# A change to a kernel

A Trainium2 kernel in raw Bass. Each change is traced through the code before it is run; then its result is given, and at the end why.

## The kernel

This version passes the check below.

~~~python
import concourse.bass as bass
from concourse import mybir
from contextlib import ExitStack
def adaln_rnn_moe_kernel(nc, x, cond, wx, wh, b, norm_scale, wg, bg, w1, b1, w2, b2, out):
    F32 = mybir.dt.float32
    F32R = mybir.dt.float32r
    U32 = mybir.dt.uint32
    ALU = mybir.AluOpType
    ACT = mybir.ActivationFunctionType
    AX = mybir.AxisListType
    N, T, D = x.shape
    E, H, I2 = w1.shape
    P = 128
    W = 512
    K = 4
    LIMIT, EPS = 7.0, 1e-05
    TL = P // N
    NT = N * T // P
    NG = 4
    EG = E // NG
    NP = E // 2
    HI, LO, HI2 = 0, 32, 64
    CHUNKS = [2, 2, 4]
    NC = len(CHUNKS)
    TILE0 = [sum(CHUNKS[:c]) for c in range(NC + 1)]
    EXPERTS = [W // (n * P) for n in CHUNKS]
    UNIT0 = [sum(E // r for r in EXPERTS[:c]) for c in range(NC + 1)]
    NU = UNIT0[NC]
    WARM, WARM_START = 128, 9
    LAG = 3
    SUM_DEPTH = 5
    GROUP0 = list(range(CHUNKS[0])) + list(range(CHUNKS[0], NT + 1, 2))
    X_SPLIT = 5
    W1_SHARED = 4
    XW_TILES = W // P
    NQ = NT // 2
    PW = 2 * P
    STEP_SLOTS = 2
    W1_AT = 2
    HEAD = TL * CHUNKS[0]
    STATS = [None] + [(TL * 2 * (q + 1) - 1 - HEAD) // STEP_SLOTS + 1 for q in range(1, NQ)]
    RSTD, GATES, GATES_T = [[None] + [v + k for v in STATS[1:]] for k in (1, 3, 4)]
    ROWS_OUT = [UNIT0[c + 1] + LAG + 3 for c in range(NC - 1)] + [None]
    ctx = ExitStack()
    with ctx:
        def sb(name, shape, dt=F32):
            return ctx.enter_context(nc.sbuf_tensor(name, shape, dt))
        def pb(name):
            return ctx.enter_context(nc.psum_tensor(name, [P, W], F32))
        def sem(name):
            return ctx.enter_context(nc.semaphore(name))
        rows = sb("rows", [N + 2, D])
        wx_sb = sb("wx_sb", [D, H])
        wh_sb = sb("wh_sb", [H, H])
        x_sb = sb("x_sb", [N, T, D])
        b1_sb = sb("b1_sb", [E, I2])
        wg_sb = sb("wg_sb", [H, E])
        bg_sb = sb("bg_sb", [P, E])
        b2_sb = sb("b2_sb", [HI2 + E, H])
        w1_sb = sb("w1_sb", [H, E, I2])
        w2_sb = sb("w2_sb", [P, E, H])
        warm = sb("warm", [P, WARM], mybir.dt.bfloat16)
        ident = sb("ident", [P, P])
        zeros = sb("zeros", [P, P])
        ones = sb("ones", [P, 1])
        neg_half = sb("neg_half", [P, 1])
        euler = sb("euler", [P, 2, K - 1])
        limit_col = sb("limit_col", [P, 1])
        iota_e = sb("iota_e", [P, E])
        pair_id = sb("pair_id", [P, E])
        select = sb("select", [P, E, P], F32R)
        wg_scaled = sb("wg_scaled", [H, E])
        b_col = sb("b_col", [P, 2])
        lim_b1a = sb("lim_b1a", [P, E])
        one_b1b = sb("one_b1b", [P, E])
        b2_hi = sb("b2_hi", [HI2 + E, H], F32R)
        b2_rows = sb("b2_rows", [P, H], F32R)
        w1_hi = sb("w1_hi", [H, E, 2, P], F32R)
        w1_lo = sb("w1_lo", [H, E, 2, P], F32R)
        w2_hi = sb("w2_hi", [P, E, H], F32R)
        w2_lo = sb("w2_lo", [P, E, H], F32R)
        xT = sb("xT", [D, NT * P])
        hT = sb("hT", [H, (T + 1) * N])
        xh = sb("xh", [H, NT * P])
        sq = sb("sq", [H, NT * P])
        xn = sb("xn", [H, NT * P])
        xn_hi = sb("xn_hi", [H, NT * P], F32R)
        xn_lo = sb("xn_lo", [H, NT * P], F32R)
        meansq = sb("meansq", [P, NT])
        rstd = sb("rstd", [P, NT])
        raw = sb("raw", [P, NT, E])
        logits = sb("logits", [P, NT, E])
        top = sb("top", [P, NT, 8])
        top_i = sb("top_i", [P, NT, 8], U32)
        top_f = sb("top_f", [P, NT, K])
        diff = sb("diff", [P, NT, K])
        expo = sb("expo", [P, NT, K])
        den = sb("den", [P, NT])
        inv = sb("inv", [P, NT])
        hot = sb("hot", [P, NT, E, K])
        gate_sum = sb("gate_sum", [P, NT, E])
        gates = sb("gates", [P, NT, E])
        gate_parts = sb("gate_parts", [P, NT, P], F32R)
        gT = sb("gT", [P, NT * P], F32R)
        relu_a = sb("relu_a", [P, 2, W])
        swish = sb("swish", [P, 3, W])
        lin = sb("lin", [P, 2, W])
        act = sb("act", [P, 2, W])
        actg = sb("actg", [P, 3, W])
        act_hi = sb("act_hi", [P, SUM_DEPTH, W], F32R)
        act_lo = sb("act_lo", [P, SUM_DEPTH, W], F32R)
        yT = sb("yT", [P, NT * P])
        y_sb = sb("y_sb", [P, NT, D])
        psA = [pb("psA0"), pb("psA1")]
        psB = [pb("psB0"), pb("psB1")]
        psG, psY, psR, psM = pb("psG"), pb("psY"), pb("psR"), pb("psM")
        rows_loaded = sem("rows_loaded")
        x0_loaded = sem("x0_loaded")
        x_loaded = sem("x_loaded")
        wx_loaded = sem("wx_loaded")
        wh_loaded = sem("wh_loaded")
        b1_loaded = sem("b1_loaded")
        wg_loaded = sem("wg_loaded")
        bg_loaded = sem("bg_loaded")
        b2_loaded = sem("b2_loaded")
        w1_loaded = [sem(f"w1_loaded{g}") for g in range(NG)]
        w2_loaded = [sem(f"w2_loaded{g}") for g in range(NG)]
        warm_ready = sem("warm_ready")
        ident_ready = sem("ident_ready")
        consts_ready = sem("consts_ready")
        x_t = sem("x_t")
        xT_ready = sem("xT_ready")
        wg_ready = sem("wg_ready")
        b2_rows_ready = sem("b2_rows_ready")
        select_ready = sem("select_ready")
        w1_ready = sem("w1_ready")
        w1_half_ready = sem("w1_half_ready")
        w1_hi_ready = sem("w1_hi_ready")
        w2_hi_ready = sem("w2_hi_ready")
        w2_ready = sem("w2_ready")
        m_mm = sem("m_mm")
        raw_mm = sem("raw_mm")
        raw_read = sem("raw_read")
        m_read = sem("m_read")
        step_mm = sem("step_mm")
        step_done = sem("step_done")
        sq_ready = sem("sq_ready")
        xh_ready = sem("xh_ready")
        rstd_ready = sem("rstd_ready")
        xn_hi_ready = sem("xn_hi_ready")
        xn_ready = sem("xn_ready")
        top_ready = sem("top_ready")
        index_ready = sem("index_ready")
        hot_ready = sem("hot_ready")
        parts_ready = sem("parts_ready")
        a_mm = sem("a_mm")
        b_mm = sem("b_mm")
        g_mm = sem("g_mm")
        y_mm = sem("y_mm")
        relu_done = sem("relu_done")
        swish_done = sem("swish_done")
        lin_done = sem("lin_done")
        act_done = sem("act_done")
        actg_done = sem("actg_done")
        hi_done = sem("hi_done")
        lo_done = sem("lo_done")
        last_lo_done = sem("last_lo_done")
        yT_ready = sem("yT_ready")
        out_mm = sem("out_mm")
        rows_ready = sem("rows_ready")
        stored = sem("stored")
        dve_chain = sem("dve_chain")
        pool_chain = sem("pool_chain")
        block = ctx.enter_context(nc.Block())
        out_v = out.rearrange("n (j s) d -> s n j d", s=TL)
        w1_v = w1.rearrange("e h i -> h e i")
        w2_v = w2.rearrange("e i h -> i e h")
        def cols(c):
            return slice(TILE0[c] * P, TILE0[c + 1] * P)
        def tiles(c):
            return slice(TILE0[c], TILE0[c + 1])
        def group_tiles(g):
            return range(GROUP0[g], GROUP0[g + 1])
        def group_cols(g, at=0):
            return slice(at + GROUP0[g] * P, at + GROUP0[g + 1] * P)
        def last_group(c):
            return GROUP0.index(TILE0[c + 1]) - 1
        def pair_tiles(q):
            return range(2 * q, 2 * q + 2)
        def pair_group(q):
            return GROUP0.index(2 * q + 2) - 1
        def first_pair(c):
            return TILE0[c] // 2
        def unit(u):
            c = max(k for k in range(NC) if UNIT0[k] <= u)
            return c, (u - UNIT0[c]) * EXPERTS[c], EXPERTS[c]
        def part(c, k):
            return slice(k * CHUNKS[c] * P, (k + 1) * CHUNKS[c] * P)
        def width(u):
            c, e0, r = unit(u)
            return r * CHUNKS[c] * P
        def pieces(u):
            h = W // 2
            return [slice(0, h), slice(h, W)] if u == NU - 1 else [slice(0, width(u))]
        def gate_bank(u):
            return psM if u == NU - 1 else psG
        def steps_at(u, slot):
            t = HEAD + STEP_SLOTS * u + slot
            return [t] if slot < STEP_SLOTS and t < T else []
        def step_psum(t):
            if t < TL:
                return psY[:, t * N:(t + 1) * N]
            k = t % (TL * XW_TILES)
            return psR[:, k * N:(k + 1) * N]
        def at(table, v):
            return [k for k, w in enumerate(table) if w is not None and w == v]
        def psM_turn(what):
            order = ["rows", "b1"] + [(k, g) for g in range(last_group(0) + 1) for k in ("stats", "rstd")]
            order.append(("gates", 0))
            later = []
            for q in range(1, NQ):
                g = pair_group(q)
                later += [(STATS[q], 1, ("stats", g)), (RSTD[q], 2, ("rstd", g)), (GATES_T[q], 3, ("gates", q))]
            later += [(ROWS_OUT[c], 4, ("out", c)) for c in range(NC - 1)]
            order += [k[2] for k in sorted(later, key=lambda k: k[:2])]
            return order.index(what) + 1
        @block.sync
        def _(sp):
            sp.dma_start(rows[0:N, :], cond).then_inc(rows_loaded, 16)
            sp.dma_start(x_sb[:, 0:TL, :], x[:, 0:TL, :]).then_inc(x0_loaded, 16)
            sp.dma_start(wx_sb[:, :], wx).then_inc(wx_loaded, 16)
            sp.dma_start(rows[N:N + 1, :], b.rearrange("(a n) -> a n", a=1)).then_inc(rows_loaded, 16)
            sp.dma_start(rows[N + 1:N + 2, :], norm_scale.rearrange("(a n) -> a n", a=1)).then_inc(rows_loaded, 16)
            sp.dma_start(x_sb[:, TL:T, :], x[:, TL:T, :]).then_inc(x_loaded, 16)
            sp.dma_start(wg_sb[:, :], wg).then_inc(wg_loaded, 16)
            for g in range(NG):
                ge = slice(g * EG, (g + 1) * EG)
                sp.dma_start(w1_sb[:, ge, :], w1_v[:, ge, :]).then_inc(w1_loaded[g], 16)
                if g == 0:
                    sp.dma_start(b1_sb[:, :], b1).then_inc(b1_loaded, 16)
                if g == 1:
                    sp.dma_start(bg_sb[:, :], bg.partition_broadcast(P)).then_inc(bg_loaded, 16)
                sp.dma_start(w2_sb[:, ge, :], w2_v[:, ge, :]).then_inc(w2_loaded[g], 16)
            for r in (HI, LO, HI2):
                sp.dma_start(b2_sb[r:r + E, :], b2).then_inc(b2_loaded, 16)
            for c in range(NC):
                if c < NC - 1:
                    sp.wait_ge(m_read, psM_turn(("out", c)))
                else:
                    sp.wait_ge(rows_ready, 2)
                for s in range(TL):
                    sp.dma_start(out_v[s][:, tiles(c), :], y_sb[s * N:(s + 1) * N, tiles(c), :]).then_inc(stored, 16)
            sp.wait_ge(stored, 16 * TL * NC)
        @block.gpsimd
        def _(pool):
            chain = [0]
            def link(ins):
                chain[0] += 1
                ins.then_inc(pool_chain, 1)
                pool.wait_ge(pool_chain, chain[0])
            pool.dma_start(wh_sb[:, :], wh).then_inc(wh_loaded, 16)
            link(nc.gpsimd.memset(zeros[:, :], 0.0))
            nc.gpsimd.affine_select(out=ident[:, :], in_=zeros[:, :], compare_op=ALU.not_equal, fill=1.0, base=0,
                                    pattern=[[-1, P]], channel_multiplier=1).then_inc(ident_ready, 1)
            nc.gpsimd.memset(ones[:, :], 1.0)
            nc.gpsimd.memset(neg_half[:, :], -0.5)
            nc.gpsimd.memset(euler[:, :, :], 2.718281828459045)
            nc.gpsimd.memset(limit_col[:, :], LIMIT)
            nc.gpsimd.memset(expo[:, :, 0:1], 1.0)
            nc.gpsimd.iota(iota_e[:, :], pattern=[[1, E]], base=0, channel_multiplier=0,
                           allow_small_or_imprecise_dtypes=True)
            nc.gpsimd.memset(gate_parts[:, :, :].bitcast(F32), 0.0).then_inc(consts_ready, 1)
            pool.wait_ge(consts_ready, 1)
            def power_rstd(g):
                ts = group_tiles(g)
                pool.wait_ge(m_read, psM_turn(("stats", g)))
                nc.gpsimd.tensor_tensor(rstd[:, ts.start:ts.stop], meansq[:, ts.start:ts.stop],
                                        neg_half[:, :].to_broadcast([P, len(ts)]), ALU.pow).then_inc(rstd_ready, 1)
            def power_expo(q):
                tq = slice(2 * q, 2 * q + 2)
                pool.wait_ge(top_ready, q + 1)
                chain[0] += 1
                nc.gpsimd.tensor_tensor(expo[:, tq, 1:K], euler[:, :, :], diff[:, tq, 1:K],
                                        ALU.pow).then_inc(pool_chain, 1)
            def place_expo(q):
                pool.wait_ge(pool_chain, chain[0])
                pool.wait_ge(index_ready, q + 1)
                for j in pair_tiles(q):
                    last = nc.gpsimd.tensor_tensor(hot[:, j, :, :], hot[:, j, :, :],
                                                   expo[:, j:j + 1, :].to_broadcast([P, E, K]), ALU.mult)
                last.then_inc(hot_ready, 1)
            def xn_low(g):
                pool.wait_ge(xn_hi_ready, g - CHUNKS[0] + 1)
                nc.gpsimd.tensor_tensor(xn_lo[:, group_cols(g)], xn[:, group_cols(g)],
                                        xn_hi[:, group_cols(g)].bitcast(F32), ALU.subtract).then_inc(xn_ready, 1)
            def w2_low(p):
                pool.wait_ge(w2_hi_ready, p + 1)
                pe_ = slice(2 * p, 2 * p + 2)
                nc.gpsimd.tensor_tensor(w2_lo[:, pe_, :], w2_sb[:, pe_, :], w2_hi[:, pe_, :].bitcast(F32),
                                        ALU.subtract).then_inc(w2_ready, 1)
            def w1_low(p):
                pool.wait_ge(w1_hi_ready, 2 * p + 2)
                pe_ = slice(2 * p, 2 * p + 2)
                nc.gpsimd.tensor_tensor(w1_lo[:, pe_, 1, :], w1_sb[:, pe_, 1::2], w1_hi[:, pe_, 1, :].bitcast(F32),
                                        ALU.subtract).then_inc(w1_half_ready, 1)
            def add_residuals(q):
                qc = slice(q * PW, (q + 1) * PW)
                pool.wait_ge(step_done, 2 * TL * (q + 1))
                pool.wait_ge(xT_ready, 3)
                nc.gpsimd.tensor_tensor(xh[:, qc], xT[:, qc], hT[:, N + q * PW:N + (q + 1) * PW],
                                        ALU.add).then_inc(xh_ready, 1)
            power_rstd(0)
            power_rstd(1)
            w2_low(0)
            power_expo(0)
            place_expo(0)
            w2_low(1)
            w2_low(2)
            for v in range(NU + 1):
                for q in at(RSTD, v - 1):
                    xn_low(pair_group(q))
                    place_expo(q)
                if 1 <= v <= NU - 1:
                    u = v - 1
                    pool.wait_ge(hi_done, u + 1)
                    if u >= SUM_DEPTH:
                        pool.wait_ge(y_mm, u - SUM_DEPTH + 1)
                    w = width(u)
                    nc.gpsimd.tensor_tensor(act_lo[:, u % SUM_DEPTH, 0:w], actg[:, u % 3, 0:w],
                                            act_hi[:, u % SUM_DEPTH, 0:w].bitcast(F32),
                                            ALU.subtract).then_inc(lo_done, 1)
                for q in at(STATS, v):
                    power_rstd(pair_group(q))
                if W1_SHARED <= v + 3 < NP:
                    w1_low(v + 3)
                if v + 3 < NP:
                    w2_low(v + 3)
                for q in at(RSTD, v):
                    power_expo(q)
                for q in at(GATES, v):
                    if q == 1:
                        add_residuals(0)
                    add_residuals(q)
        @block.scalar
        def _(acte):
            acte.wait_ge(ident_ready, 1)
            nc.scalar.activation(act[:, 0, 0:1], zeros[:, 0:1], ACT.Gelu_apprx_sigmoid)
            def tanh(t):
                acte.wait_ge(step_mm, t + 1)
                nc.scalar.activation(hT[:, (t + 1) * N:(t + 2) * N], step_psum(t), ACT.Tanh,
                                     bias=b_col[:, 0:1]).then_inc(step_done, 1)
            def w1_high(k):
                p, a = k // 2, k % 2
                pe_ = slice(2 * p, 2 * p + 2)
                acte.wait_ge(w1_loaded[2 * p // EG], 16)
                nc.scalar.activation(w1_hi[:, pe_, a, :], w1_sb[:, pe_, a::2], ACT.Copy).then_inc(w1_hi_ready, 1)
            def w2_high(p):
                pe_ = slice(2 * p, 2 * p + 2)
                acte.wait_ge(w2_loaded[2 * p // EG], 16)
                nc.scalar.activation(w2_hi[:, pe_, :], w2_sb[:, pe_, :], ACT.Copy).then_inc(w2_hi_ready, 1)
            def square(g):
                acte.wait_ge(step_done, TL * GROUP0[g + 1])
                nc.scalar.activation(sq[:, group_cols(g)], hT[:, group_cols(g, N)], ACT.Square).then_inc(sq_ready, 1)
            def copy_gates(q):
                m = psM_turn(("gates", q))
                acte.wait_ge(m_mm, m)
                nc.scalar.activation(gT[:, q * PW:(q + 1) * PW], psM[:, 0:PW], ACT.Copy).then_inc(m_read, 1)
            def copy_rows(c):
                m = psM_turn(("out", c))
                acte.wait_ge(m_mm, m)
                nc.scalar.activation(y_sb[:, tiles(c), :].rearrange("p j d -> p (j d)"), psM[:, 0:CHUNKS[c] * P],
                                     ACT.Copy).then_inc(m_read, 1)
            def act_high(u):
                if u >= SUM_DEPTH:
                    acte.wait_ge(y_mm, u - SUM_DEPTH + 1)
                for k, o in enumerate(pieces(u)):
                    acte.wait_ge(actg_done, u + 1 + k)
                    nc.scalar.activation(act_hi[:, u % SUM_DEPTH, o], actg[:, u % 3, o],
                                         ACT.Copy).then_inc(hi_done, 1)
            acte.wait_ge(m_read, psM_turn("rows"))
            for t in range(HEAD):
                tanh(t)
                if t == TL:
                    square(0)
                elif t == HEAD - 1:
                    square(1)
                elif W1_AT <= t:
                    w1_high(t - W1_AT - (t > TL))
            acte.wait_ge(consts_ready, 1)
            for k in range(HEAD - W1_AT - 2, 2 * NP):
                w1_high(k)
                if k >= 2 * NP - 3:
                    w2_high(k - 2 * NP + 3)
            for u in range(NU):
                for q in at(GATES_T, u - 1):
                    copy_gates(q)
                for c in at(ROWS_OUT, u - 1):
                    copy_rows(c)
                c, e0, r = unit(u)
                if u == 0:
                    acte.wait_ge(m_read, psM_turn("b1"))
                acte.wait_ge(a_mm, u + 1)
                if u >= 2:
                    acte.wait_ge(swish_done, u - 1)
                for k in range(r):
                    if k == 1:
                        for t in steps_at(u, 0):
                            tanh(t)
                    o = part(c, k)
                    last = nc.scalar.activation(relu_a[:, u % 2, o], psA[u % 2][:, o], ACT.Relu, scale=-1.0,
                                                bias=lim_b1a[:, e0 + k:e0 + k + 1])
                last.then_inc(relu_done, 1)
                acte.wait_ge(relu_done, u + 1)
                if u >= 3:
                    acte.wait_ge(act_done, u - 2)
                w = width(u)
                nc.scalar.activation(swish[:, u % 3, 0:w], relu_a[:, u % 2, 0:w], ACT.Gelu_apprx_sigmoid, scale=-1.0,
                                     bias=limit_col[:, :]).then_inc(swish_done, 1)
                for t in steps_at(u, 1):
                    tanh(t)
                for q in at(STATS, u + 1):
                    square(pair_group(q))
                if u >= 1:
                    act_high(u - 1)
                if u + 3 < NP:
                    w2_high(u + 3)
            act_high(NU - 1)
            acte.wait_ge(out_mm, 1)
            nc.scalar.activation(y_sb[:, NT - 4:NT - 2, :].rearrange("p j d -> p (j d)"), psA[0][:, 0:PW],
                                 ACT.Copy).then_inc(rows_ready, 1)
        @block.vector
        def _(dve):
            chain = [0]
            def link(ins):
                chain[0] += 1
                ins.then_inc(dve_chain, 1)
                dve.wait_ge(dve_chain, chain[0])
            def stats(g):
                ts = group_tiles(g)
                n = len(ts)
                dve.wait_ge(m_mm, psM_turn(("stats", g)))
                mean = nc.vector.tensor_scalar(meansq[:, ts.start:ts.stop], psM[:, 0:n], 1.0 / H, EPS, ALU.mult,
                                               ALU.add)
                if g < CHUNKS[0]:
                    mean.then_inc(m_read, 1)
                else:
                    copy_raw(ts, psM).then_inc(m_read, 1)
            def copy_raw(ts, bank):
                return nc.vector.tensor_copy(raw[:, ts.start:ts.stop, :], bank[:, 16:16 + len(ts) * E]
                                             .rearrange("p (j e) -> p j e", e=E))
            def normalise(g):
                m = psM_turn(("rstd", g))
                dve.wait_ge(m_mm, m)
                nc.vector.scalar_tensor_tensor(xn[:, group_cols(g)], hT[:, group_cols(g, N)], b_col[:, 1:2],
                                               psM[:, 0:len(group_tiles(g)) * P], ALU.mult, ALU.mult).then_inc(m_read, 1)
                dve.wait_ge(m_read, m)
                hi = nc.vector.tensor_copy(xn_hi[:, group_cols(g)], xn[:, group_cols(g)])
                if g >= CHUNKS[0]:
                    hi.then_inc(xn_hi_ready, 1)
                    return
                link(hi)
                nc.vector.tensor_tensor(xn_lo[:, group_cols(g)], xn[:, group_cols(g)],
                                        xn_hi[:, group_cols(g)].bitcast(F32), ALU.subtract).then_inc(xn_ready, 1)
            def mark(ins):
                chain[0] += 1
                ins.then_inc(dve_chain, 1)
            def settled():
                dve.wait_ge(dve_chain, chain[0])
            def route_logits(q):
                dve.wait_ge(rstd_ready, pair_group(q) + 1)
                for j in pair_tiles(q):
                    last = nc.vector.scalar_tensor_tensor(logits[:, j, :], raw[:, j, :], rstd[:, j:j + 1], bg_sb[:, :],
                                                          ALU.mult, ALU.add)
                mark(last)
            def route_top(q):
                settled()
                for j in pair_tiles(q):
                    last = nc.vector.max(top[:, j, :], logits[:, j, :])
                mark(last)
            def route_index(q):
                settled()
                ts = slice(2 * q, 2 * q + 2)
                nc.vector.tensor_tensor(diff[:, ts, :], top[:, ts, 0:K], top[:, ts, 0:1].to_broadcast([P, 2, K]),
                                        ALU.subtract).then_inc(top_ready, 1)
                for j in pair_tiles(q):
                    last = nc.vector.max_index(top_i[:, j, :], top[:, j, :], logits[:, j, :])
                mark(last)
            def route_float(q):
                settled()
                mark(nc.vector.tensor_copy(top_f[:, 2 * q:2 * q + 2, :], top_i[:, 2 * q:2 * q + 2, 0:K]))
            def route_hot(q):
                settled()
                for j in pair_tiles(q):
                    last = nc.vector.tensor_tensor(
                        hot[:, j, :, :], iota_e[:, :].rearrange("p (e o) -> p e o", o=1).to_broadcast([P, E, K]),
                        top_f[:, j:j + 1, :].to_broadcast([P, E, K]), ALU.is_equal)
                last.then_inc(index_ready, 1)
            def gates_sum(q):
                dve.wait_ge(hot_ready, q + 1)
                ts = slice(2 * q, 2 * q + 2)
                nc.vector.tensor_reduce(gate_sum[:, ts, :], hot[:, ts, :, :], AX.X, ALU.add)
                mark(nc.vector.tensor_reduce(den[:, ts], expo[:, ts, :], AX.X, ALU.add))
            def gates_inverse(q):
                settled()
                mark(nc.vector.reciprocal(inv[:, 2 * q:2 * q + 2], den[:, 2 * q:2 * q + 2]))
            def gates_scale(q):
                settled()
                ts = slice(2 * q, 2 * q + 2)
                mark(nc.vector.tensor_tensor(
                    gates[:, ts, :], gate_sum[:, ts, :],
                    inv[:, ts].rearrange("p (j o) -> p j o", o=1).to_broadcast([P, 2, E]), ALU.mult))
            def gates_high(q):
                settled()
                ts = slice(2 * q, 2 * q + 2)
                mark(nc.vector.tensor_copy(
                    gate_parts[:, ts, :].rearrange("p j (a e) -> p j a e", a=P // HI2)[:, :, :, 0:E],
                    gates[:, ts, :].rearrange("p j (o e) -> p j o e", o=1).to_broadcast([P, 2, P // HI2, E])))
            def gates_low(q):
                settled()
                ts = slice(2 * q, 2 * q + 2)
                nc.vector.tensor_tensor(gate_parts[:, ts, LO:LO + E], gates[:, ts, :],
                                        gate_parts[:, ts, HI:HI + E].bitcast(F32),
                                        ALU.subtract).then_inc(parts_ready, 1)
            def copy_gates(q):
                m = psM_turn(("gates", q))
                dve.wait_ge(m_mm, m)
                nc.vector.tensor_copy(gT[:, q * PW:(q + 1) * PW], psM[:, 0:PW]).then_inc(m_read, 1)
            def w1_low(p):
                pe_ = slice(2 * p, 2 * p + 2)
                for a in range(2 if p < W1_SHARED else 1):
                    dve.wait_ge(w1_hi_ready, 2 * p + a + 1)
                    last = nc.vector.tensor_tensor(w1_lo[:, pe_, a, :], w1_sb[:, pe_, a::2],
                                                   w1_hi[:, pe_, a, :].bitcast(F32), ALU.subtract)
                last.then_inc(w1_ready, 1)
            def round_b2():
                dve.wait_ge(b2_loaded, 48)
                link(nc.vector.tensor_copy(b2_hi[HI2:HI2 + E, :], b2_sb[HI2:HI2 + E, :]))
                nc.vector.tensor_copy(b2_rows[HI:HI + E, :], b2_sb[HI:HI + E, :])
                nc.vector.tensor_copy(b2_rows[LO:LO + E, :], b2_sb[LO:LO + E, :])
                nc.vector.tensor_tensor(b2_rows[HI2:HI2 + E, :], b2_sb[HI2:HI2 + E, :],
                                        b2_hi[HI2:HI2 + E, :].bitcast(F32), ALU.subtract).then_inc(b2_rows_ready, 1)
            def add_h(c):
                dve.wait_ge(y_mm, UNIT0[c + 1])
                dve.wait_ge(xh_ready, first_pair(c + 1))
                nc.vector.tensor_tensor(yT[:, cols(c)], xh[:, cols(c)], psY[:, 0:CHUNKS[c] * P],
                                        ALU.add).then_inc(yT_ready, 1)
            nc.vector.memset(warm[:, :], 0.0).then_inc(warm_ready, 1)
            nc.vector.memset(b2_rows[:, :].bitcast(F32), 0.0)
            dve.wait_ge(m_mm, psM_turn("rows"))
            nc.vector.tensor_copy(hT[:, 0:N], psM[:, 0:N])
            nc.vector.tensor_copy(b_col[:, :], psM[:, N:N + 2]).then_inc(m_read, 1)
            dve.wait_ge(x_t, 1)
            nc.vector.tensor_copy(xT[:, 0:P], psB[0][:, 0:P]).then_inc(xT_ready, 1)
            dve.wait_ge(m_read, psM_turn("rows"))
            dve.wait_ge(wg_loaded, 16)
            nc.vector.tensor_scalar(wg_scaled[:, :], wg_sb[:, :], b_col[:, 1:2], None, ALU.mult).then_inc(wg_ready, 1)
            dve.wait_ge(x_t, 2)
            nc.vector.tensor_copy(xT[:, P:4 * P], psB[1][:, 0:3 * P]).then_inc(xT_ready, 1)
            dve.wait_ge(ident_ready, 1)
            link(nc.vector.tensor_tensor(pair_id[:, :], ident[:, HI:HI + E], ident[:, LO:LO + E], ALU.add))
            nc.vector.tensor_copy(select[:, :, :], pair_id[:, :].rearrange("p (e o) -> p e o", o=1)
                                  .to_broadcast([P, E, P])).then_inc(select_ready, 1)
            dve.wait_ge(m_mm, psM_turn("b1"))
            nc.vector.tensor_scalar(lim_b1a[:, :], psM[:, 0:E], -1.0, LIMIT, ALU.mult, ALU.add)
            nc.vector.tensor_scalar(one_b1b[:, :], psM[:, E:2 * E], 1.0, None, ALU.add).then_inc(m_read, 1)
            w1_low(0)
            stats(0)
            w1_low(1)
            normalise(0)
            stats(1)
            dve.wait_ge(raw_mm, 1)
            copy_raw(pair_tiles(0), psB[0]).then_inc(raw_read, 1)
            round_b2()
            dve.wait_ge(consts_ready, 1)
            dve.wait_ge(bg_loaded, 16)
            normalise(1)
            route_logits(0)
            route_top(0)
            route_index(0)
            route_float(0)
            route_hot(0)
            w1_low(2)
            dve.wait_ge(x_t, 3)
            nc.vector.tensor_copy(xT[:, 4 * P:NT * P], psG[:, 0:(NT - 4) * P]).then_inc(xT_ready, 1)
            gates_sum(0)
            gates_inverse(0)
            gates_scale(0)
            gates_high(0)
            gates_low(0)
            for v in range(NU + 1):
                for c in range(NC - 1):
                    if v == UNIT0[c + 1] + LAG:
                        add_h(c)
                for q in at(RSTD, v - 1):
                    normalise(pair_group(q))
                for q in at(GATES_T, v):
                    gates_low(q)
                if v < NU:
                    c, e0, r = unit(v)
                    dve.wait_ge(b_mm, v + 1)
                    for k in range(r):
                        o = part(c, k)
                        last = nc.vector.tensor_scalar(lin[:, v % 2, o], psB[v % 2][:, o],
                                                       one_b1b[:, e0 + k:e0 + k + 1], LIMIT + 1.0, ALU.add, ALU.min)
                    last.then_inc(lin_done, 1)
                for q in at(STATS, v):
                    stats(pair_group(q))
                for q in at(RSTD, v):
                    route_logits(q)
                for q in at(RSTD, v - 1):
                    route_float(q)
                for q in at(GATES, v):
                    gates_sum(q)
                if 1 <= v <= NU:
                    u = v - 1
                    dve.wait_ge(g_mm, u + 1)
                    dve.wait_ge(act_done, u + 1)
                    if u >= 3:
                        dve.wait_ge(lo_done, u - 2)
                    for o in pieces(u):
                        nc.vector.tensor_tensor(actg[:, u % 3, o], act[:, u % 2, o], gate_bank(u)[:, o],
                                                ALU.mult).then_inc(actg_done, 1)
                for q in at(RSTD, v):
                    route_top(q)
                for q in at(RSTD, v - 1):
                    route_hot(q)
                for q in at(GATES, v):
                    gates_inverse(q)
                if v < NU:
                    dve.wait_ge(lin_done, v + 1)
                    dve.wait_ge(swish_done, v + 1)
                    w = width(v)
                    nc.vector.scalar_tensor_tensor(act[:, v % 2, 0:w], lin[:, v % 2, 0:w], 1.0 - LIMIT,
                                                   swish[:, v % 3, 0:w], ALU.max, ALU.mult).then_inc(act_done, 1)
                if v + 3 < NP:
                    w1_low(v + 3)
                if v == 0:
                    copy_gates(0)
                for q in at(RSTD, v):
                    route_index(q)
                for q in at(GATES, v):
                    gates_scale(q)
                    gates_high(q)
                if v == NU:
                    u = v - 1
                    for k, o in enumerate(pieces(u)):
                        dve.wait_ge(hi_done, u + 1 + k)
                        nc.vector.tensor_tensor(act_lo[:, u % SUM_DEPTH, o], actg[:, u % 3, o],
                                                act_hi[:, u % SUM_DEPTH, o].bitcast(F32),
                                                ALU.subtract).then_inc(last_lo_done, 1)
            dve.wait_ge(y_mm, NU)
            dve.wait_ge(xh_ready, NQ)
            for k in range(2):
                o = slice((NT - 4 + 2 * k) * P, (NT - 2 + 2 * k) * P)
                nc.vector.tensor_tensor(yT[:, o], xh[:, o], psY[:, k * PW:(k + 1) * PW], ALU.add).then_inc(yT_ready, 1)
            dve.wait_ge(out_mm, 2)
            nc.vector.tensor_copy(y_sb[:, NT - 2:NT, :], psA[1][:, 0:PW].rearrange("p (j d) -> p j d", d=D)
                                  ).then_inc(rows_ready, 1)
        @block.tensor
        def _(pe):
            def turn(what):
                if psM_turn(what) > 1:
                    pe.wait_ge(m_read, psM_turn(what) - 1)
            def transpose_x(j, bank, k):
                for s in range(TL):
                    o = k * P + s * N
                    last = nc.tensor.transpose(bank[:, o:o + N], x_sb[:, j * TL + s, :], ident[0:N, 0:N])
                return last
            def x_wx(j, n):
                pe.wait_ge(xT_ready, 1 if j == 0 else 2 if j < XW_TILES else 3)
                k = j % XW_TILES
                bank = psY if j == 0 else psR
                nc.tensor.matmul(bank[:, k * P:(k + n) * P], wx_sb[:, :], xT[:, j * P:(j + n) * P], start=True,
                                 stop=True, skip_group_check=True)
            def step(t):
                if t:
                    pe.wait_ge(step_done, t)
                if t == XW_TILES * TL:
                    x_wx(XW_TILES, NT - XW_TILES)
                nc.tensor.matmul(step_psum(t), wh_sb[:, :], hT[:, t * N:(t + 1) * N], start=False, stop=True,
                                 skip_group_check=True).then_inc(step_mm, 1)
            def sums(g):
                pe.wait_ge(sq_ready, g + 1)
                turn(("stats", g))
                for k, j in enumerate(group_tiles(g)):
                    last = nc.tensor.matmul(psM[:, k:k + 1], sq[:, j * P:(j + 1) * P], ones[:, :], start=True, stop=True)
                return last
            def raw_logits(ts, bank):
                for k, j in enumerate(ts):
                    last = nc.tensor.matmul(bank[:, 16 + k * E:16 + (k + 1) * E], hT[:, N + j * P:N + (j + 1) * P],
                                            wg_scaled[:, :], start=True, stop=True)
                return last
            def lay_rstd(g):
                pe.wait_ge(rstd_ready, g + 1)
                turn(("rstd", g))
                for k, j in enumerate(group_tiles(g)):
                    last = nc.tensor.transpose(psM[:, k * P:(k + 1) * P], rstd[:, j:j + 1].to_broadcast([P, P]),
                                               ident[:, :])
                last.then_inc(m_mm, 1)
            def keep_warm(n):
                for _ in range(n):
                    nc.tensor.matmul(psA[1][:, 0:WARM], warm[:, 0:P], warm[:, 0:WARM], start=True, stop=True)
            def transpose_gates(q):
                pe.wait_ge(parts_ready, q + 1)
                turn(("gates", q))
                for k, j in enumerate(pair_tiles(q)):
                    last = nc.tensor.transpose(psM[:, k * P:(k + 1) * P], gate_parts[:, j, :].bitcast(F32),
                                               ident[:, :])
                last.then_inc(m_mm, 1)
            def up(u, a, bank, done):
                c, e0, r = unit(u)
                for k in range(r):
                    o = bank[:, part(c, k)]
                    for m, (w, x_part) in enumerate(((w1_hi, xn_hi), (w1_lo, xn_hi), (w1_hi, xn_lo))):
                        last = nc.tensor.matmul(o, w[:, e0 + k, a, :], x_part[:, cols(c)], start=(m == 0), stop=(m == 2))
                last.then_inc(done, 1)
            def lay_gates(u):
                c, e0, r = unit(u)
                n = CHUNKS[c] * P
                if u == UNIT0[c]:
                    pe.wait_ge(m_read, psM_turn(("gates", first_pair(c + 1) - 1)))
                if u == NU - 1:
                    pe.wait_ge(m_read, psM_turn(("out", NC - 2)))
                elif u >= 1:
                    pe.wait_ge(actg_done, u)
                for k in range(r):
                    last = nc.tensor.matmul(gate_bank(u)[:, k * n:(k + 1) * n], select[:, e0 + k, :], gT[:, cols(c)],
                                            start=True, stop=True)
                last.then_inc(g_mm, 1)
            def down(u):
                c, e0, r = unit(u)
                n = CHUNKS[c] * P
                if u == UNIT0[c]:
                    if c:
                        pe.wait_ge(yT_ready, c)
                    nc.tensor.matmul(psY[:, 0:n], b2_rows[:, :], gT[:, cols(c)], start=True, stop=False)
                pe.wait_ge(hi_done, u + len(pieces(u)))
                if c == 0:
                    pe.wait_ge(w2_ready, (e0 + r - 1) // 2 + 1)
                for k in range(r):
                    for w in (w2_hi, w2_lo):
                        nc.tensor.matmul(psY[:, 0:n], w[:, e0 + k, :], act_hi[:, u % SUM_DEPTH, part(c, k)],
                                         start=False, stop=False)
                if u < NU - 1:
                    pe.wait_ge(lo_done, u + 1)
                else:
                    pe.wait_ge(last_lo_done, len(pieces(u)))
                for k in range(r):
                    last = nc.tensor.matmul(psY[:, 0:n], w2_hi[:, e0 + k, :], act_lo[:, u % SUM_DEPTH, part(c, k)],
                                            start=False, stop=(e0 + k == E - 1))
                last.then_inc(y_mm, 1)
            def transpose_out(c):
                pe.wait_ge(yT_ready, c + 1)
                turn(("out", c))
                for k in range(CHUNKS[c]):
                    j = TILE0[c] + k
                    last = nc.tensor.transpose(psM[:, k * P:(k + 1) * P], yT[:, j * P:(j + 1) * P], ident[:, :])
                last.then_inc(m_mm, 1)
            pe.wait_ge(warm_ready, 1)
            keep_warm(WARM_START)
            pe.wait_ge(ident_ready, 1)
            pe.wait_ge(rows_loaded, 48)
            nc.tensor.transpose(psM[:, 0:N + 2], rows[:, :], ident[0:N + 2, 0:N + 2]).then_inc(m_mm, 1)
            pe.wait_ge(x0_loaded, 16)
            transpose_x(0, psB[0], 0).then_inc(x_t, 1)
            pe.wait_ge(wx_loaded, 16)
            pe.wait_ge(wh_loaded, 16)
            pe.wait_ge(m_read, psM_turn("rows"))
            x_wx(0, 1)
            for t in range(HEAD):
                step(t)
                if t == 0:
                    pe.wait_ge(x_loaded, 16)
                if t < 3:
                    last = transpose_x(t + 1, psB[1], t)
                if t == 2:
                    last.then_inc(x_t, 1)
                if t == 3:
                    x_wx(1, 1)
                if t == 4:
                    pe.wait_ge(b1_loaded, 16)
                    turn("b1")
                    for a in range(2):
                        last = nc.tensor.transpose(psM[:, a * E:(a + 1) * E], b1_sb[:, a::2], ident[0:E, 0:E])
                    last.then_inc(m_mm, 1)
                if t == TL + 1:
                    pe.wait_ge(consts_ready, 1)
                    sums(0).then_inc(m_mm, 1)
                if 3 <= t < HEAD - 1:
                    keep_warm(1)
                if t == HEAD - 1:
                    lay_rstd(0)
            sums(1).then_inc(m_mm, 1)
            pe.wait_ge(wg_ready, 1)
            raw_logits(pair_tiles(0), psB[0]).then_inc(raw_mm, 1)
            for j in range(4, NT):
                if j == X_SPLIT:
                    lay_rstd(1)
                last = transpose_x(j, psG, j - 4)
            last.then_inc(x_t, 1)
            x_wx(2, XW_TILES - 2)
            for v in range(NU + LAG):
                if v < NU:
                    c, e0, r = unit(v)
                    if c == 0:
                        pe.wait_ge(w1_ready, (e0 + r - 1) // 2 + 1)
                    if v == UNIT0[c]:
                        pe.wait_ge(xn_ready, last_group(c) + 1)
                    if v >= 2:
                        pe.wait_ge(relu_done, v - 1)
                    up(v, 0, psA[v % 2], a_mm)
                    for t in steps_at(v, 0):
                        step(t)
                    if v == 1:
                        transpose_gates(0)
                        pe.wait_ge(b2_rows_ready, 1)
                        pe.wait_ge(select_ready, 1)
                    for q in at(STATS, v):
                        sums(pair_group(q))
                        raw_logits(pair_tiles(q), psM).then_inc(m_mm, 1)
                    if v >= 2:
                        pe.wait_ge(lin_done, v - 1)
                    if v == 0:
                        pe.wait_ge(raw_read, 1)
                    if c == 0 and (e0 + r - 1) // 2 >= W1_SHARED:
                        pe.wait_ge(w1_half_ready, (e0 + r - 1) // 2 - W1_SHARED + 1)
                    up(v, 1, psB[v % 2], b_mm)
                if 1 <= v <= NU:
                    lay_gates(v - 1)
                for t in steps_at(v, 1):
                    step(t)
                if v >= LAG:
                    down(v - LAG)
                for q in at(RSTD, v):
                    lay_rstd(pair_group(q))
                for q in at(GATES_T, v):
                    transpose_gates(q)
                for c in at(ROWS_OUT, v):
                    transpose_out(c)
            for k in range(2):
                pe.wait_ge(yT_ready, NC + k)
                for i in range(2):
                    j = NT - 4 + 2 * k + i
                    last = nc.tensor.transpose(psA[k][:, i * P:(i + 1) * P], yT[:, j * P:(j + 1) * P], ident[:, :])
                last.then_inc(out_mm, 1)
_INS = ["x", "cond_1024", "L0_cond_Wx", "L0_cond_Wh", "L0_cond_b", "L0_ffn_norm_scale", "L0_ffn_wg", "L0_ffn_bg",
        "L0_ffn_w1", "L0_ffn_b1", "L0_ffn_w2", "L0_ffn_b2"]
def kernel(**inputs):
    import numpy as _np
    import concourse.bacc as _bacc
    from concourse import mybir as _mybir
    from concourse.bass_utils import run_bass_kernel_spmd as _run
    nc = _bacc.Bacc("TRN2", target_bir_lowering=False, num_devices=1)
    arrays, args = {}, []
    for name in _INS:
        a = _np.ascontiguousarray(inputs[name])
        arrays[f"in_{name}"] = a
        args.append(nc.dram_tensor(f"in_{name}", a.shape, _mybir.dt.from_np(a.dtype), kind="ExternalInput").ap())
    out = nc.dram_tensor("out", inputs["x"].shape, _mybir.dt.float32, kind="ExternalOutput").ap()
    adaln_rnn_moe_kernel(nc, *args, out)
    r = _run(nc, [arrays], core_ids=[0])
    return r.results[0]["out"]
~~~

## The check

Each version is built for the chip and then run in the instruction-level simulator with its race detector on. The run must end, and the outputs must be finite and agree with the reference within bounds. A version can fail by a data race, a semaphore race, a deadlock, NaN or inf, wrong values, a read of memory that it has not written, or a refusal by the build. The simulator fills memory that was never written with NaN and refuses most reads of bytes that still belong to an earlier tile.

## Change 1, to the kernel above

~~~diff
--- before.py
+++ after.py
@@ -71,7 +71,8 @@
         select = sb("select", [P, E, P], F32R)
         wg_scaled = sb("wg_scaled", [H, E])
         b_col = sb("b_col", [P, 2])
-        lim_b1a = sb("lim_b1a", [P, E])
+        b1a = sb("b1a", [P, E])
+        gelu_limit = sb("gelu_limit", [P, 1])
         one_b1b = sb("one_b1b", [P, E])
         b2_hi = sb("b2_hi", [HI2 + E, H], F32R)
         b2_rows = sb("b2_rows", [P, H], F32R)
@@ -102,10 +103,9 @@
         gates = sb("gates", [P, NT, E])
         gate_parts = sb("gate_parts", [P, NT, P], F32R)
         gT = sb("gT", [P, NT * P], F32R)
-        relu_a = sb("relu_a", [P, 2, W])
         swish = sb("swish", [P, 3, W])
         lin = sb("lin", [P, 2, W])
-        act = sb("act", [P, 2, W])
+        lin_gated = sb("lin_gated", [P, 2, W])
         actg = sb("actg", [P, 3, W])
         act_hi = sb("act_hi", [P, SUM_DEPTH, W], F32R)
         act_lo = sb("act_lo", [P, SUM_DEPTH, W], F32R)
@@ -157,10 +157,10 @@
         b_mm = sem("b_mm")
         g_mm = sem("g_mm")
         y_mm = sem("y_mm")
-        relu_done = sem("relu_done")
         swish_done = sem("swish_done")
         lin_done = sem("lin_done")
-        act_done = sem("act_done")
+        gelu_limit_ready = sem("gelu_limit_ready")
+        gated_done = sem("gated_done")
         actg_done = sem("actg_done")
         hi_done = sem("hi_done")
         lo_done = sem("lo_done")
@@ -344,7 +344,8 @@
         @block.scalar
         def _(acte):
             acte.wait_ge(ident_ready, 1)
-            nc.scalar.activation(act[:, 0, 0:1], zeros[:, 0:1], ACT.Gelu_apprx_sigmoid)
+            acte.wait_ge(consts_ready, 1)
+            nc.scalar.activation(gelu_limit[:, :], limit_col[:, :], ACT.Gelu_apprx_sigmoid).then_inc(gelu_limit_ready, 1)
             def tanh(t):
                 acte.wait_ge(step_mm, t + 1)
                 nc.scalar.activation(hT[:, (t + 1) * N:(t + 2) * N], step_psum(t), ACT.Tanh,
@@ -400,22 +401,16 @@
                 if u == 0:
                     acte.wait_ge(m_read, psM_turn("b1"))
                 acte.wait_ge(a_mm, u + 1)
-                if u >= 2:
-                    acte.wait_ge(swish_done, u - 1)
+                if u >= 3:
+                    acte.wait_ge(actg_done, u - 2)
                 for k in range(r):
                     if k == 1:
                         for t in steps_at(u, 0):
                             tanh(t)
                     o = part(c, k)
-                    last = nc.scalar.activation(relu_a[:, u % 2, o], psA[u % 2][:, o], ACT.Relu, scale=-1.0,
-                                                bias=lim_b1a[:, e0 + k:e0 + k + 1])
-                last.then_inc(relu_done, 1)
-                acte.wait_ge(relu_done, u + 1)
-                if u >= 3:
-                    acte.wait_ge(act_done, u - 2)
-                w = width(u)
-                nc.scalar.activation(swish[:, u % 3, 0:w], relu_a[:, u % 2, 0:w], ACT.Gelu_apprx_sigmoid, scale=-1.0,
-                                     bias=limit_col[:, :]).then_inc(swish_done, 1)
+                    last = nc.scalar.activation(swish[:, u % 3, o], psA[u % 2][:, o], ACT.Gelu_apprx_sigmoid,
+                                                bias=b1a[:, e0 + k:e0 + k + 1])
+                last.then_inc(swish_done, 1)
                 for t in steps_at(u, 1):
                     tanh(t)
                 for q in at(STATS, u + 1):
@@ -557,11 +552,12 @@
             dve.wait_ge(x_t, 2)
             nc.vector.tensor_copy(xT[:, P:4 * P], psB[1][:, 0:3 * P]).then_inc(xT_ready, 1)
             dve.wait_ge(ident_ready, 1)
+            dve.wait_ge(gelu_limit_ready, 1)
             link(nc.vector.tensor_tensor(pair_id[:, :], ident[:, HI:HI + E], ident[:, LO:LO + E], ALU.add))
             nc.vector.tensor_copy(select[:, :, :], pair_id[:, :].rearrange("p (e o) -> p e o", o=1)
                                   .to_broadcast([P, E, P])).then_inc(select_ready, 1)
             dve.wait_ge(m_mm, psM_turn("b1"))
-            nc.vector.tensor_scalar(lim_b1a[:, :], psM[:, 0:E], -1.0, LIMIT, ALU.mult, ALU.add)
+            nc.vector.tensor_copy(b1a[:, :], psM[:, 0:E])
             nc.vector.tensor_scalar(one_b1b[:, :], psM[:, E:2 * E], 1.0, None, ALU.add).then_inc(m_read, 1)
             w1_low(0)
             stats(0)
@@ -614,24 +610,27 @@
                 if 1 <= v <= NU:
                     u = v - 1
                     dve.wait_ge(g_mm, u + 1)
-                    dve.wait_ge(act_done, u + 1)
-                    if u >= 3:
-                        dve.wait_ge(lo_done, u - 2)
-                    for o in pieces(u):
-                        nc.vector.tensor_tensor(actg[:, u % 3, o], act[:, u % 2, o], gate_bank(u)[:, o],
-                                                ALU.mult).then_inc(actg_done, 1)
+                    dve.wait_ge(lin_done, u + 1)
+                    if u >= 2:
+                        dve.wait_ge(actg_done, u - 1)
+                    w = width(u)
+                    nc.vector.scalar_tensor_tensor(lin_gated[:, u % 2, 0:w], lin[:, u % 2, 0:w], 1.0 - LIMIT,
+                                                   gate_bank(u)[:, 0:w], ALU.max, ALU.mult).then_inc(gated_done, 1)
                 for q in at(RSTD, v):
                     route_top(q)
                 for q in at(RSTD, v - 1):
                     route_hot(q)
                 for q in at(GATES, v):
                     gates_inverse(q)
-                if v < NU:
-                    dve.wait_ge(lin_done, v + 1)
-                    dve.wait_ge(swish_done, v + 1)
-                    w = width(v)
-                    nc.vector.scalar_tensor_tensor(act[:, v % 2, 0:w], lin[:, v % 2, 0:w], 1.0 - LIMIT,
-                                                   swish[:, v % 3, 0:w], ALU.max, ALU.mult).then_inc(act_done, 1)
+                if 1 <= v <= NU:
+                    u = v - 1
+                    dve.wait_ge(gated_done, u + 1)
+                    dve.wait_ge(swish_done, u + 1)
+                    if u >= 3:
+                        dve.wait_ge(lo_done, u - 2)
+                    for o in pieces(u):
+                        nc.vector.scalar_tensor_tensor(actg[:, u % 3, o], swish[:, u % 3, o], gelu_limit[:, 0:1],
+                                                       lin_gated[:, u % 2, o], ALU.min, ALU.mult).then_inc(actg_done, 1)
                 if v + 3 < NP:
                     w1_low(v + 3)
                 if v == 0:
@@ -722,7 +721,7 @@
                 if u == NU - 1:
                     pe.wait_ge(m_read, psM_turn(("out", NC - 2)))
                 elif u >= 1:
-                    pe.wait_ge(actg_done, u)
+                    pe.wait_ge(gated_done, u)
                 for k in range(r):
                     last = nc.tensor.matmul(gate_bank(u)[:, k * n:(k + 1) * n], select[:, e0 + k, :], gT[:, cols(c)],
                                             start=True, stop=True)
@@ -807,7 +806,7 @@
                     if v == UNIT0[c]:
                         pe.wait_ge(xn_ready, last_group(c) + 1)
                     if v >= 2:
-                        pe.wait_ge(relu_done, v - 1)
+                        pe.wait_ge(swish_done, v - 1)
                     up(v, 0, psA[v % 2], a_mm)
                     for t in steps_at(v, 0):
                         step(t)
~~~

### Trace

1. The diff, in order.
   - Allocations: `lim_b1a` becomes `b1a` [P, E]; `gelu_limit` [P, 1] is new; `relu_a` goes; `act` becomes `lin_gated`, of the same shape.
   - Semaphores: `relu_done` and `act_done` go; `gelu_limit_ready` and `gated_done` come.
   - Scalar start: waits for `consts_ready`, then writes `gelu_limit` from `limit_col`.
   - Scalar unit loop: one Gelu per part from `psA[u % 2]` into `swish[:, u % 3, o]`; wait on `actg_done`.
   - Vector setup: wait on `gelu_limit_ready`; `b1a` copied from `psM[:, 0:E]`.
   - Vector unit loop: `lin_gated` from `lin` and `gate_bank(u)`, then `actg` from `swish`, `gelu_limit` and `lin_gated`, both for u = v-1.
   - Tensor: `lay_gates` waits on `gated_done`; the `psA` guard becomes `swish_done`.

2. Leftover names. The removed hunks held the uses of `relu_a`, `relu_done`, `lim_b1a`, `act_done` and the `act` buffer: Relu, the old Gelu, both vector products, the vector setup of `lim_b1a`, the Tensor guard and the dummy Gelu. The remaining `act_high`, `act_hi` and `act_lo` are other names. SBUF shrinks by `relu_a` (4 KiB per partition), so no sum is due.

3. Start-up. Can `acte.wait_ge(consts_ready, 1)` close a cycle? Pool reaches `.then_inc(consts_ready, 1)` after one DMA issue and memsets, waiting only on its own `pool_chain`, for the `zeros` memset. It needs nothing from scalar, so the wait ends. `limit_col` is set by a Pool memset before the one that increments. The Trainium skill says the Pool cores do not synchronise between instructions, but completion is signalled when all eight are done; each core runs its share in turn, so every core has passed the earlier memset. The [P, 1] result covers 128 partitions, and vector waits for it ahead of `pair_id`, long before the first `actg`. Vector's preceding waits (`m_mm`, `x_t`, `m_read`, `wg_loaded`, `ident_ready`) come from Tensor, vector's own earlier copy, DMA and Pool; the first step's tanh needs `m_read` from the earlier vector copy. No cycle.

4. Arithmetic. Before: gelu(7 - relu(7 - a - b1)) = gelu(min(a + b1, 7)). Now: min(gelu(a + b1), gelu(7)). For positive inputs the sigmoid gelu rises, so the cap agrees; for negative inputs its value is not positive and the min leaves it alone. Is b1 now added with the right sign? `psA` holds a, scale is the default 1, and `b1a` is the plain copy, so yes. The old product max(lin, -6) * swish * gate is now (max(lin, -6) * gate) * min(swish, limit); only the rounding order moves. A large negative input reached Gelu before as well, unclamped below. Values hold.

5. `b1a` readiness. The copy is followed by `one_b1b`, whose increment is `m_read`; scalar waits `psM_turn("b1")` at u = 0. The vector queue is strict FIFO, but issue order alone is not the point: the later instruction carries the increment, and both run on one datapath. The warning on the Trainium skill's page on VectorE concerns a same-engine read after write; here the reader is on another engine behind the semaphore. Closed by `acte.wait_ge(m_read, psM_turn("b1"))`.

6. Unit counts. The schedule fits N = 32 and E = 16: TL = 4, HEAD = 8, UNIT0 = [0, 8, 16, 32], NU = 32. The literal dimensions are not printed, but the following guards are symbolic in u and NU.

7. `swish`, three slots. Can scalar overwrite slot u % 3 while vector reads unit u-3? At u = 3 scalar waits `actg_done` >= 1: unit 0's product done. At u = 16 it waits 14: units 0..13, and slot 1 was last used by 13. At u = 31 it waits 29: units 0..28, and 28 is the slot's last user. Only unit 31 increments twice, so the counts do not shift early. The read side waits `swish_done` >= u+1, attached to the last part of the unit. Both directions are ordered.

8. `psA`. At v = 2 Tensor waits `swish_done` >= 1 and writes `psA[0]`, last read by unit 0's Gelu. At v = 31 it waits 30, covering units 0..29. The final output transposes into `psA` come after `yT_ready`, behind `y_mm` = NU, hence behind `hi_done`, `actg_done` and vector's `swish_done` >= 32. No bank conflict there.

9. `lin`, two slots. Its reader has moved one trip later. Trip v writes slot v % 2 while unit v-1 waits in the other slot. At v = 2 the write reuses slot 0; unit 0's read ran at v = 1 and was followed there by `dve.wait_ge(gated_done, 1)`. At v = 32 no new `lin` is written, and unit 31 is read. Does the RAW have a wait? `dve.wait_ge(lin_done, u + 1)` is there. Closed.

10. `lin_gated` and `actg`. Slot u % 2 is rewritten after `actg_done` >= u-1: at u = 2, 1, covering unit 0; at u = 31, 30, covering 29. The product reads it after `gated_done` >= u+1. `actg[u % 3]` is rewritten after `lo_done` >= u-2; Pool's unit u-3 subtract waited on `hi_done` u-2, so scalar's read is finished too. Unit 31 still has two `actg` pieces with two increments, matching `act_high` and the tail's `hi_done` waits.

11. `psG`. Tensor writes the gates of unit u after `gated_done` >= u, so units 0..u-1 have been read; the `actg` product no longer touches PSUM. For u = 0 the `gates` turn comes from vector's `copy_gates(0)`, issued after the `xT` copy from `psG`, whose completion falls before `gates_sum(0)` and the settled chain. For u = 31 the bank is `psM`, guarded by `m_read` for the last `out`; nothing writes `psM` later.

12. Does the moved work make a cycle? Trip v of vector waits `b_mm` v+1, then `g_mm` v, then `swish_done` v. Tensor at trip v does `up` a, `up` b, `lay_gates(v-1)`, the last needing `gated_done` v-1 from vector trip v-1. Scalar's unit v-1 needs `a_mm` v and `actg_done` v-3. Each points to an earlier trip or an earlier place in the same one. v = 0: vector takes `b_mm` 1, then `copy_gates(0)`, served by Tensor at v = 1 after `up(1, 0)`, which has no `swish_done` wait. v = 9: `lay_gates(8)` needs scalar's gates copy at u = 9, ahead of unit 9 and behind `act_high(7)`, which needs `actg_done` 8 from vector trip 8. v = 32: `swish_done` 32 comes from scalar's last trip, whose `act_high(30)` needs `actg_done` 31 from vector trip 31. All end.

13. Legality. The gated product has one PSUM input, `gate_bank(u)`, and one SBUF input, within the skill's limit of one PSUM tensor for VectorE. The `actg` product has two SBUF inputs and an SBUF pointer scalar, all from partition 0 with 128 partitions, so no quadrant mismatch. `b1a` is an fp32 [128, E] copy. The Gelu bias is a [P, 1] slice. Nothing to refuse.

14. Weighing. Every rotated buffer has a counted wait in both directions, and each new name is written before its first read. The riskiest access is the `swish` overwrite now ordered against the vector product instead of the removed `act`; `acte.wait_ge(actg_done, u - 2)` closes it. The forecast is a pass, with residual doubt over rounding bounds alone.

Verdict before the run: it passes the check (chance of passing: 93 in 100).

### Result

The version passed the check. It also gave the right result on a Trainium2 chip.

## Why change 1 passed

A near version failed with a data race:

~~~text
RaceCondition: Single-core race (core 0)
WRITE(lin_gated) without proper synchronization with prior op READ(lin_gated) which is DVE instruction #56, but this WRITE is only synchronized with DVE instructions through #55.
[cut]
~~~

From that version to this one:

~~~diff
--- before.py
+++ after.py
@@ -106,5 +106,5 @@
         swish = sb("swish", [P, 3, W])
         lin = sb("lin", [P, 2, W])
-        lin_gated = sb("lin_gated", [P, W])
+        lin_gated = sb("lin_gated", [P, 2, W])
         actg = sb("actg", [P, 3, W])
         act_hi = sb("act_hi", [P, SUM_DEPTH, W], F32R)
@@ -612,6 +612,8 @@
                     dve.wait_ge(g_mm, u + 1)
                     dve.wait_ge(lin_done, u + 1)
+                    if u >= 2:
+                        dve.wait_ge(actg_done, u - 1)
                     w = width(u)
-                    nc.vector.scalar_tensor_tensor(lin_gated[:, 0:w], lin[:, u % 2, 0:w], 1.0 - LIMIT,
+                    nc.vector.scalar_tensor_tensor(lin_gated[:, u % 2, 0:w], lin[:, u % 2, 0:w], 1.0 - LIMIT,
                                                    gate_bank(u)[:, 0:w], ALU.max, ALU.mult).then_inc(gated_done, 1)
                 for q in at(RSTD, v):
@@ -629,5 +631,5 @@
                     for o in pieces(u):
                         nc.vector.scalar_tensor_tensor(actg[:, u % 3, o], swish[:, u % 3, o], gelu_limit[:, 0:1],
-                                                       lin_gated[:, o], ALU.min, ALU.mult).then_inc(actg_done, 1)
+                                                       lin_gated[:, u % 2, o], ALU.min, ALU.mult).then_inc(actg_done, 1)
                 if v + 3 < NP:
                     w1_low(v + 3)
~~~

The weak place is the reuse of `lin_gated`. Vector writes it for unit u and reads it in the `actg` product; both run on the Vector engine, so a later write needs a wait or an explicit drain to be ordered behind that read.

The starting kernel got this order indirectly. `lay_gates` waited on `actg_done`, so `dve.wait_ge(g_mm, u + 1)` also covered the previous unit's product, which read `act`. The change releases the gate bank on `gated_done`, and that increment precedes the `actg` product. `g_mm` therefore no longer proves that the previous unit's `lin_gated` has been read.

The passing version replaces this with two slots and `dve.wait_ge(actg_done, u - 1)` for `u >= 2`. For u = 2 it waits for 1, so unit 0, the last user of slot 0, is finished.

The near version has one slot and no such wait. Its message names a WRITE(lin_gated) not ordered after READ(lin_gated), DVE instruction #56, with synchronisation only through #55. The READ is the `actg` product and the WRITE a later unit's gated product; #55 is likely the gated product that increments `gated_done`. The rule comes from the message; the Trainium skill's page on VectorE warns of a same-engine read after a write without a semaphore, and does not speak of this write after a read. The near version on a chip: not run.

The trace in hindsight. Step 10 decided it: with two slots, `actg_done` >= u-1 covers unit u-2, giving 1 at u = 2 and 30 at u = 31; recounted, both hold.

Step 14 ranks "the `swish` overwrite" as riskiest, while the near version failed at `lin_gated`; step 10 had closed that access, but without noting that `g_mm` had lost its cover of the previous unit's product when `lay_gates` moved to `gated_done`.

Step 6 rests on guessed dimensions, N = 32 and E = 16. Step 11's "completion falls before" for the `xT` copy rests on Vector queue order, since none of the waits quoted there is on `xT_ready`.

The pass settles the rounding doubt of step 14, and the chip run gave the right result too.

To carry over. When a change moves a cross-engine release to an earlier instruction, list every buffer whose reuse the old release protected indirectly. For a buffer written and read on the Vector engine, find the counted wait that covers the last reader of the slot.
